# A change to a kernel

A Trainium2 kernel in raw Bass. Each change is traced through the code before it is run; then its result is given, and at the end why.

## The inputs

From the reference program:

~~~python
kernel_name = 'mk_decoder_postln_d1_seqx_r8_d3d1ed'
~~~

The reference program's inputs, by name, type and shape:

~~~text
x: float32 [64, 64, 256]
ctx_2048: float32 [64, 64, 256]
L0_attn_qkv_w: float32 [768, 256]
L0_attn_qkv_b: float32 [768]
L0_attn_out_w: float32 [256, 256]
L0_attn_out_b: float32 [256]
L0_attn_alibi_slopes: float32 [16]
L0_xattn_Wh: float32 [2, 128, 128]
L0_xattn_wg_w: float32 [256, 256]
L0_xattn_wo_w: float32 [256, 256]
L0_xattn_gn_gamma: float32 [256]
L0_xattn_gn_beta: float32 [256]
L0_ffn_gate_w: float32 [64, 256]
L0_ffn_experts_w1: float32 [64, 176, 256]
L0_ffn_experts_w2: float32 [64, 256, 176]
L0_ffn_shared_gate_up: float32 [704, 256]
L0_ffn_shared_down: float32 [256, 352]
~~~

## The kernel

This version passes the check below. Parts that the changes do not touch are left out, as marked.

~~~python
from contextlib import ExitStack
import math
import numpy as np
import concourse.bass as bass
from concourse import mybir
F32 = mybir.dt.float32
BF16 = mybir.dt.bfloat16
I32 = mybir.dt.int32
U32 = mybir.dt.uint32
ACT = mybir.ActivationFunctionType
ALU = mybir.AluOpType
AX = mybir.AxisListType.X
P = 128
B, S, D = 64, 64, 256
T = B * S
NT = T // P
# ... lines 17 to 19 left out
E, I, K = 64, 176, 6
# ... lines 21 to 33 left out
ORD = NT + 1
# ... lines 35 to 37 left out
PER_TILE = {"pt_ready": 2, "pt_evac": 2, "w1_copied": 4, "w2_copied": 4, "h_ready": 2, "gu_ready": 2, "uplace_done": 2, "page_steps": len(PAGE)}
IM = 128
IR = I - IM
IQ = 64
W1 = 2 * (IM + IQ)
UW = W1 + 2 * D
QUAD_CREDIT = {"ux_evac": 4, "silu_done": 5, "y_evac": 6}
CREDIT = 6
def decoder_layer(nc, a, out):
    listd = nc.dram_tensor("expert_rows", ((BLOCKS + 1) * P, ROW), F32, kind="Internal").ap()
    yd = nc.dram_tensor("expert_results", (T * K, D), F32, kind="Internal").ap()
    with ExitStack() as ctx:
        def sb(name, shape, dt=F32):
            return ctx.enter_context(nc.sbuf_tensor(name, shape, dt))
        sems = {}
        def sem(name):
            if name not in sems:
                sems[name] = ctx.enter_context(nc.semaphore(name))
            return sems[name]
        def ev(name, t):
            n = PER_TILE.get(name, 1)
            return sem(name), (t + 1 + CREDIT) * n
        def paged(step, t):
            return sem("page_steps"), (t + CREDIT) * len(PAGE) + PAGE.index(step) + 1
        def clipped(name, t):
            return ev(name, min(t, NT - 1) if isinstance(t, int) else t)
        def half(name, t, h):
            return sem(name), (t + CREDIT) * 2 + h + 1
        def credit(eng, *names):
            for name in names:
                eng.sem_inc(sem(name), QUAD_CREDIT.get(name, CREDIT) * PER_TILE.get(name, 1))
        def drain(lags, ways, since, until=None):
            deep = -(-max(l for l, _ in lags) // ways) * ways
            for s in range(NT + since, NT + (deep if until is None else until)):
                for l, f in lags:
                    if 0 <= s - l < NT:
                        f((s - l) // ways, (s - l) % ways)
        def tiles(eng, lags, ways=2, until=None):
            deep = -(-max(l for l, _ in lags) // ways) * ways
            for s in range(deep):
                for l, f in lags:
                    if s - l >= 0:
                        f((s - l) // ways, (s - l) % ways)
            with eng.Fori(0, (NT - deep) // ways) as i:
                for r in range(ways):
# ... lines 83 to 88 stand in the diff
            return sem(name), q + 1 + QUAD_CREDIT[name]
        def quads(eng, lags, looked_up=(), table=None, per=1, top=1 << 12):
            deep = 4
            looped = eng.value_load(looped_n[0:1, 0:1], min_val=T * K // P // 8 - deep // 2, max_val=BLOCKS // 8 - deep // 2)
            def words_of(q):
                return [eng.value_load(table[0:1, bass.ds(q * per + v, 1)], min_val=0, max_val=top - 1) for v in range(per)]
            def run(k_of, wanted, words=None, then=None):
                for s in range(2):
                    of_lag = {l: words[l][s] for l in words} if words else {}
                    for n, (l, f) in enumerate(lags):
                        if wanted(s - l):
                            k, u = k_of(s - l), (s - l) % 2
                            if f in looked_up:
                                if l not in of_lag:
                                    of_lag[l] = words_of(2 * k + u)
                                f(k, u, *of_lag[l])
                            else:
                                f(k, u)
                        if n == 0 and then is not None:
                            then(s)
            for g in range(deep // 2):
                run(lambda x: (x + 2 * g) // 2, lambda x: x + 2 * g >= 0)
            ahead = {}
            for l in sorted({l for l, f in lags if f in looked_up}):
                ahead[l] = []
                for n in range(2 * per):
                    reg = eng.alloc_register()
                    ahead[l].append(reg)
                    eng.reg_load(reg, table[0:1, (deep - l) * per + n:(deep - l) * per + n + 1])
            with eng.Fori(0, looped) as i:
                if looked_up:
                    words = {l: [[eng.snap(ahead[l][r * per + v], min_val=0, max_val=top - 1) for v in range(per)]
                                 for r in range(2)] for l in ahead}
                    def load_ahead(s):
                        for l in ahead:
                            for n in range(s * per, (s + 1) * per):
                                eng.reg_load(ahead[l][n], table[0:1, bass.ds(i * (2 * per) + (deep - l + 2) * per + n, 1)])
                    run(lambda x: i + (deep + x) // 2, lambda x: True, words, load_ahead)
                else:
                    run(lambda x: i + (deep + x) // 2, lambda x: True)
            for g in range(deep // 2):
                run(lambda x: looped + (deep + x + 2 * g) // 2, lambda x: x + 2 * g < 0)
        consts = {}
        def const(name, src, shape, dt=F32):
            consts[name] = (sb("c_" + name, shape, dt), src)
# ... lines 134 to 160 left out
        places = const("places", a["places"], [P, NT, K])
# ... lines 162 to 172 left out
        xall = sb("xall", [P, NT, D])
        arena = sb("arena", [P, NT * 2 * P + 10816])
# ... lines 175 to 181 left out
        xtall = part([NT, 2, P])
# ... lines 183 to 196 left out
        for name in ("ln1", "gn", "ln2", "ln3"):
# ... lines 198 to 200 left out
        shift = {(name, u): (sb(f"{name}_nm{u}", [P, 1]), sb(f"{name}_sh{u}", [P, 1]))
                 for name in ("ln1", "gn", "ln2", "ln3") for u in range(2)}
        for u in range(2):
            ln["ln3", 2 + u] = ln["gn", u]
            shift["ln3", 2 + u] = shift["gn", u]
# ... lines 206 to 225 left out
        wsum, winv = (sb(n, [P, NT]) for n in ("wsum", "winv"))
        weights = sb("weights", [P, NT, K])
        pair_ve, pair_nm, pair_rs, pair_sh = ([sb(f"pair_{n}{u}", [P, 2]) for u in range(2)] for n in ("ve", "nm", "rs", "sh"))
        fill, after, offset, need, jump, base, place, current = (
            sb(n, [P, E]) for n in ("fill", "after", "offset", "need", "jump", "base", "place", "current"))
        pages = [sb(f"pages{u}", [P, E]) for u in range(2)]
        taken_now, kept_pages = (sb(n, [P, E]) for n in ("taken_now", "kept_pages"))
        hits, hit_pages = (part([NT, NT])[0:E] for i in range(2))
# ... lines 234 to 239 left out
        taken_of, is_taken, count_of, nth = (spare[1][0:E, i * NT:(i + 1) * NT] for i in range(4))
        page_list, starts = (spare[1][0:E, 4 * NT + i * ORD:4 * NT + (i + 1) * ORD] for i in range(2))
        pages_of = spare[1][0:E, 4 * NT + 2 * ORD:4 * NT + 2 * ORD + E]
        cum_t = spare[1][0:E, 4 * NT + 2 * ORD + E:4 * NT + 2 * ORD + E + 1]
# ... lines 244 to 268 left out
        x_used[0] = NT * 2 * P
# ... lines 270 to 295 left out
        ps_taken = psum[0:E, 4, 0:NT]
# ... lines 297 to 319 left out
        def two(stage):
            return lambda k, u: stage(2 * k + u // 2, u % 2)
# ... lines 322 to 333 left out
        def _(sp):
# ... lines 335 to 343 left out
            def fill(k, u):
# ... lines 345 to 347 left out
                if isinstance(k, int) and 2 <= 2 * k + u < 6:
# ... lines 349 to 354 left out
            tiles(sp, [(0, load_a), (0, fill), (6, load_b)])
# ... lines 356 to 359 left out
            sp.wait_ge(*ev("s_ready", NT - 1))
            tiles(sp, [(0, load_c)], ways=4)
            prime(sp, "out_st0", "out_st1", "out_st2", "out_st3")
            sp.wait_ge(*ev("zw_ready", NT - 1))
# ... lines 364 to 405 left out
            tiles(sp, [(0, load_e)], ways=4)
        @block.tensor
        def _(pe):
# ... lines 409 to 413 left out
            def project_v(k, u):
# ... lines 415 to 418 left out
                if isinstance(t, int) and t == 1:
# ... lines 420 to 440 left out
            def prob_transpose(h):
                def stage(k, u):
                    t = 2 * k + u
                    if h == 0:
                        pe.wait_ge(*ev("exp_done", t))
                    pe.wait_ge(*half("pt_evac", t + h - 1, 1 - h))
                    for g in range(4):
                        g2 = 4 * h + g
                        q = pe.transpose(ps_pt[:, g, :], prob[u][:, 2 * g2:2 * g2 + 2, :]
                                         .rearrange("p a s -> p (a s)"), ident[:])
                    q.then_inc(sem("pt_ready"), 1)
                return stage
# ... lines 453 to 460 left out
            def scores(k, u):
# ... lines 462 to 466 left out
                if not isinstance(t, int) or t > 6:
# ... lines 468 to 502 left out
            def b_mix(k, u):
# ... lines 504 to 506 left out
                if isinstance(t, int) and t == 0:
# ... lines 508 to 522 left out
            tiles(pe, [(0, project_v), (0, project_qk), (7, b_scores), (5, b_transpose), (1, prob_transpose(0)), (6, b_mix),
                       (3, out_project), (0, scores), (1, prob_transpose(1)), (2, out_transpose), (1, attend)])
            pe.wait_ge(*ev("ln1_sum", NT - 1))
            pe.wait_ge(sem("late_consts"), n_late)
            pe.wait_ge(*ev("a_kept", NT - 1))
# ... lines 528 to 531 left out
            def c_z_gate(k, u):
                t = 4 * k + u
                pe.wait_ge(*ld("cn_ld", k, u))
                pe.wait_ge(*ev("w_evac", t - 1))
# ... lines 536 to 541 left out
                q.then_inc(sem("zw_ready"), 1)
            def c_out(k, u):
                t = 2 * k + u
                pe.wait_ge(*ev("z_evac", t))
                pe.wait_ge(*ev("gn_done", t - 1))
                for h in range(RH):
                    q = pe.matmul(ps_co[:, h * P:(h + 1) * P], zt[u][:, h, :], wh[:, h, :], start=True, stop=True)
                q.then_inc(sem("co_ready"), 1)
            def c_transpose(k, u):
                t = 2 * k + u
                pe.wait_ge(*ev("gn_done", t))
                pe.wait_ge(*ev("yt_done", t - 1))
                for c in range(2):
                    q = pe.transpose(ps_ct[:, c, :], ln["gn", u][5][:, c * P:(c + 1) * P], ident[:])
                q.then_inc(sem("ct_ready"), 1)
            def c_project(k, u):
                t = 2 * k + u
                pe.wait_ge(*ev("gt_done", t))
                pe.wait_ge(*ev("xsh_done", t - 4))
                for c in range(2):
                    q = pe.matmul(ps_cr, gt[u][:, c, :], wo[:, c, :], start=c == 0, stop=c == 1)
                q.then_inc(sem("cr_ready"), 1)
            def x2_transpose(k, u):
                t = 4 * k + u
                pe.wait_ge(*ev("ln2_done", t))
                pe.wait_ge(*ev("x2t_evac", t - 1))
                for c in range(2):
                    q = pe.transpose(ps_x2t[:, c, :], row[u][:, c * P:(c + 1) * P], ident[:])
                q.then_inc(sem("x2t_ready"), 1)
            def router(k, u):
                t = 2 * k + u
                pe.wait_ge(*ev("x2t_evac", t))
                pe.wait_ge(*ev("rank_read", t - 1))
                for c in range(2):
                    q = pe.matmul(ps_lg, x2t[u][:, c, :], wgate[:, c, :], start=c == 0, stop=c == 1)
                q.then_inc(sem("lg_ready"), 1)
            def ranks(k, u):
                t = 2 * k + u
                pe.wait_ge(*ev("mask_done", t))
                for ps, w in ((ps_before, tri), (ps_total, ones)):
                    q = pe.matmul(ps, w[:], chosen[u][:], start=True, stop=True)
                q.then_inc(sem("rank_ready"), 1)
            def shared_up(g):
                ps = (ps_g, ps_u)[g]
                def stage(k, u):
# ... lines 587 to 592 stand in the diff
                            col = g * SH + SE[m]
                            q = pe.matmul(ps[:, m, :], sgu[:, c, col:col + P], x2t[u][:, c, :],
                                          start=c == 0, stop=c == 1)
                    q.then_inc(sem("gu_ready"), 1)
                return stage
            def shared_down(k, u):
                t = 2 * k + u
                pe.wait_ge(*ev("sh_done", t))
                pe.wait_ge(*ev("xsh_done", t - 1))
                pe.wait_ge(*clipped("ln2_sum", t + 3))
# ... lines 603 to 626 stand in the diff
                q = 2 * k + u
                pe.wait_ge(*quad("silu_done", q))
                pe.wait_ge(*quad("y_evac", q - 1))
                pe.wait_ge(*ev("w2_copied", q))
                for v in range(4):
                    pe.matmul(ps_uy[:, v, :], uhm[:, 4 * u + v, :], uw[:, 4 * u + v, 2 * (IM + IQ) + D:UW],
                              start=True, stop=False)
                for v in range(4):
                    own = slice(v % 2 * IQ, v % 2 * IQ + IR)
                    m = pe.matmul(ps_uy[:, v, :], uhr[own, 2 * u + v // 2, :], uw[own, 4 * u + v, 2 * (IM + IQ):2 * (IM + IQ) + D],
                                  start=False, stop=True)
                m.then_inc(sem("y_ready"), 1)
            def b_up(k, u):
                q = 2 * k + u
                pe.wait_ge(*quad("ux_evac", q))
                pe.wait_ge(*quad("silu_done", q - 1))
                pe.wait_ge(*ev("w1_copied", q))
                for j in range(2):
                    for c in range(2):
                        for h in range(2):
                            v = 2 * j + h
                            m = pe.matmul(ps_hr[h * IQ:(h + 1) * IQ, j * P:(j + 1) * P],
                                          uw[:, 4 * u + v, c * (IM + IQ) + IM:(c + 1) * (IM + IQ)],
                                          uxt[:, 8 * u + 2 * v + c, :], start=c == 0, stop=c == 1)
                m.then_inc(sem("h_ready"), 1)
                for v in range(4):
                    for c in range(2):
                        m = pe.matmul(ps_hm[:, v * P:(v + 1) * P], uw[:, 4 * u + v, c * (IM + IQ):c * (IM + IQ) + IM],
                                      uxt[:, 8 * u + 2 * v + c, :], start=c == 0, stop=c == 1)
                m.then_inc(sem("h_ready"), 1)
            def b_x_t(k, u):
                q = 2 * k + u
                pe.wait_ge(sem(f"ur_ld{u}"), 64 * (k + 1))
                pe.wait_ge(*quad("ux_evac", q - 1))
                for v in range(4):
                    for c in range(2):
                        m = pe.transpose(ps_ux[:, v // 2, (2 * (v % 2) + c) * P:(2 * (v % 2) + c + 1) * P],
                                         ur[:, 4 * u + v, c * P:(c + 1) * P], ident[:])
                m.then_inc(sem("ux_ready"), 1)
            quads(pe, [(1, b_x_t), (4, b_down), (2, b_up)])
        @block.scalar
        def _(act):
            load_consts(act, "qkv_consts", qkv_consts[1:])
            load_consts(act, "bias_consts", bias_consts)
            act.preload_act_table(ACT.Exp)
            credit(act, "v_evac", "ln1_done", "gn_done", "ln2_done", "ln3_done", "q_evac", "exp_done", "pt_evac", "ot_evac", "xbt_evac", "z_evac", "w_evac", "yt_done",
                   "x2t_evac", "lg_evac", "ntop_done", "wexp_done", "tope_done", "th_done",
# ... lines 674 to 678 left out
            def load_xt(k, u):
                t = 2 * k + u
                if not isinstance(t, int) or t >= 2:
# ... lines 682 to 703 left out
            def pt_evac(h):
                def stage(k, u):
                    t = 2 * k + u
                    if h == 0:
                        act.wait_ge(*ev("o_ready", t - 2))
                    act.wait_ge(*half("pt_ready", t, h))
                    act.activation(pt[u][:, 4 * h:4 * h + 4, :], ps_pt, ACT.Copy).then_inc(sem("pt_evac"), 1)
                return stage
            def v_evac(k, u):
# ... lines 713 to 715 left out
                if isinstance(t, int) and t == 1:
# ... lines 717 to 735 left out
            tiles(act, [(2, v_evac), (3, exps), (2, q_evac), (7, xbt_evac), (3, pt_evac(0)), (0, load_xt), (6, apply1),
                        (3, pt_evac(1)), (4, ot_evac)])
            act.wait_ge(sem("late_consts"), n_late)
            def z_evac(k, u):
# ... lines 740 to 742 left out
                act.activation(zt[u][:], ps_z, ACT.Copy).then_inc(sem("z_evac"), 1)
            def w_evac(k, u):
# ... lines 745 to 747 left out
                act.activation(wt[u][:], ps_w, ACT.Relu).then_inc(sem("w_evac"), 1)
            def group_apply(k, u):
                t = 2 * k + u
                act.wait_ge(*ev("ct_ready", t - 2))
                act.wait_ge(*ev("pair_done", t))
                act.activation(ln["gn", u][5][:], ps_co, ACT.Identity, bias=pair_sh[u][:, 0:1],
                               scale=pair_rs[u][:, 0:1]).then_inc(sem("gn_done"), 1)
            def apply2(k, u):
                t = 4 * k + u
                act.wait_ge(*ev("scattered", t - 4))
                act.wait_ge(*ev("xsh_done", t - 4))
                act.activation(row[u][:, D + K:ROW], slot(places, t), ACT.Copy)
                act.wait_ge(*ev("pair_done", t + 2))
                own = u % 2
                act.activation(row[u][:, 0:D], ln["ln2", u % 2][0][:], ACT.Identity, bias=pair_sh[own][:, 1:2],
                               scale=pair_rs[own][:, 1:2]).then_inc(sem("ln2_done"), 1)
            def scale_shift(k, u):
                t = 2 * k + u
                act.wait_ge(*ev("ct_ready", t))
                act.wait_ge(*ev("gt_done", t - 2))
                for c in range(2):
                    q = act.activation(yt[u][:, c, :], ps_ct[:, c, :], ACT.Identity, bias=beta[:, c:c + 1],
                                       scale=gamma[:, c:c + 1])
                q.then_inc(sem("yt_done"), 1)
            def x2t_evac(k, u):
                t = 2 * k + u
                act.wait_ge(*ev("x2t_ready", t))
                act.wait_ge(*ev("gu_ready", t - 2))
                act.activation(x2t[u][:], ps_x2t, ACT.Copy).then_inc(sem("x2t_evac"), 1)
            def lg_evac(k, u):
                t = 2 * k + u
                act.wait_ge(*ev("lg_ready", t))
                act.wait_ge(*ev("rest_done", t - 2))
                act.activation(lg[u][:, 0:E], ps_lg, ACT.Copy).then_inc(sem("lg_evac"), 1)
            def top6_negative(k, u):
                t = 2 * k + u
                act.wait_ge(*ev("top_done", t))
                act.wait_ge(*ev("wexp_done", t - 2))
                act.activation(ntop[u][:], top[u][:, 0:1], ACT.Copy, scale=-1.0).then_inc(sem("ntop_done"), 1)
            def w_exp(k, u):
                t = 2 * k + u
                act.wait_ge(*ev("ntop_done", t))
                act.activation(slot(weights, t), top[u][:, 0:K], ACT.Exp, bias=ntop[u][:],
                               accum_out=wsum[:, bass.ds(t, 1)]).then_inc(sem("wexp_done"), 1)
            def top6_float(k, u):
                t = 4 * k + u
                act.wait_ge(*ev("topi_done", t))
                act.activation(row[u][:, D:D + K], topi[u % 2][:, 0:K], ACT.Copy).then_inc(sem("tope_done"), 1)
            def th_g(k, u):
                t = 2 * k + u
# ... lines 798 to 806 stand in the diff
            def load_rows(k, u, *pages_of_two):
                q = 2 * k + u
                act.wait_ge(*ev("ux_ready", q - 2))
                act.wait_ge(*ev("uplace_done", q - 2))
                settle(act)
                for v in range(4):
                    word = pages_of_two[v // 2]
                    page = word >> 8 if v % 2 else word & 255
                    act.dma_start(ur[:, 4 * u + v, :], listd[bass.ds(page * P, P), :]).then_inc(sem(f"ur_ld{u}"), 16)
            def y_evac(k, u):
                act.wait_ge(*ev("y_ready", 2 * k + u))
                act.wait_ge(sem(f"y_out{u}"), 64 * k + 16)
                act.activation(uy[:, 4 * u:4 * u + 2, :], ps_uy[:, 0:2, :], ACT.Copy)
                act.activation(uy[:, 4 * u + 2:4 * u + 4, :], ps_uy[:, 2:4, :], ACT.Copy).then_inc(sem("y_evac"), 1)
            def silu(k, u):
                q = 2 * k + u
                act.wait_ge(*ev("y_ready", q - 2))
                act.wait_ge(*half("h_ready", q, 0))
                act.activation(uhr[:, 2 * u:2 * u + 2, :], ps_hr.rearrange("p (b n) -> p b n", b=2), ACT.Silu)
                act.wait_ge(*half("h_ready", q, 1))
                act.activation(uhm[:, 4 * u:4 * u + 4, :], ps_hm.rearrange("p (b n) -> p b n", b=4), ACT.Silu)\
                   .then_inc(sem("silu_done"), 1)
            quads(act, [(0, load_rows), (4, y_evac), (2, silu)], (load_rows,), order, 2, 1 << 16)
            def apply3(k, u):
                act.wait_ge(*stored("out_st", k, u))
                norm_apply("ln3", 4 * k + u, u, ln["ln3", u][0][:])
            def store_e(k, u):
                t = 4 * k + u
                act.wait_ge(*ev("ln3_done", t))
                act.dma_start(out[rows(t), :], ln["ln3", u][5][:]).then_inc(sem(f"out_st{u}"), 16)
            tiles(act, [(0, apply3), (0, store_e)], ways=4)
            for u in range(4):
                act.wait_ge(sem(f"out_st{u}"), 16 * (NT // 4 + 1))
        @block.gpsimd
        def _(pool):
            pool.memset(eps[:, 0:1], LN_EPS).then_inc(sem("pool_const"), 1)
            pool.memset(eps[:, 1:2], GN_EPS).then_inc(sem("pool_const"), 1)
            pool.memset(mhalf[:], -0.5).then_inc(sem("pool_const"), 1)
            pool.memset(minus[:], -1.0).then_inc(sem("pool_const"), 1)
            for h in range(2):
                pool.dma_start(junk[0:1, 12 + h:13 + h], a["ident"][0:1, h:h + 1]).then_inc(sem(f"y_out{h}"), 16)
            pool.wait_ge(sem("pool_const"), 4)
            credit(pool, "xnb_done", "ln1_rstd", "ln3_rstd", "scattered", "ln1_var", "ln3_var", "ln1_pow", "ln3_pow",
                   "pair_pow")
            pool.wait_ge(sem("first_consts"), n_first)
            def rstd(name, col, ways=2):
                def stage(k, u):
                    t = ways * k + u
                    _, _, mv, ve, rs, _ = ln[name, u]
                    pool.wait_ge(*ev(name + "_mv", t))
                    pool.tensor_tensor(ve[:], mv[:, 1:2], eps[:, col:col + 1], ALU.add).then_inc(sem(name + "_var"), 1)
                    pool.wait_ge(*ev(name + "_var", t))
                    pool.wait_ge(*ev(name + "_done", t - ways))
                    pool.tensor_tensor(rs[:], ve[:], mhalf[:], ALU.pow)
                    nm, sh_ = shift[name, u]
                    pool.tensor_tensor(nm[:], mv[:, 0:1], minus[:], ALU.mult).then_inc(sem(name + "_pow"), 1)
                    pool.wait_ge(*ev(name + "_pow", t))
                    pool.tensor_tensor(sh_[:], nm[:], rs[:], ALU.mult).then_inc(sem(name + "_rstd"), 1)
                return stage
# ... lines 866 to 870 left out
            tiles(pool, [(0, add_bias), (2, rstd("ln1", 0))])
            pool.wait_ge(sem("filled"), 16 * 2 * NT)
# ... lines 873 to 881 left out
            def scatter(k, u):
                t = 4 * k + u
                if isinstance(t, int) and NT - 4 <= t <= NT - 3:
# ... lines 885 to 895 left out
            tiles(pool, [(1, pair), (5, scatter), (6, scatter_end)], ways=4)
# ... lines 897 to 906 left out
            tiles(pool, [(0, rstd("ln3", 0, 4))], ways=4)
        @block.vector
        def _(dve):
# ... lines 910 to 920 left out
            credit(dve, "k_evac", "s_read", "max_done", "centred", "rinv_done", "o_norm", "ln1_sum",
# ... lines 922 to 924 left out
                   "rank_read", "dest_done", "sg_done", "sh_done", "xsh_done", "xb_kept", "a_kept", "ux_evac", "w1_copied", "w2_copied",
# ... lines 926 to 933 left out
            def norm_stats(name, t, u, src, ways=2):
                norm_sums(name, t, u, src)
                norm_mean(name, t, u, ways)
            def norm_sums(name, t, u, src):
                dve.bn_stats(ln[name, u][1][:], src).then_inc(sem(name + "_stat"), 1)
            def norm_mean(name, t, u, ways=2):
                _, st, mv, _, _, _ = ln[name, u]
                dve.wait_ge(*ev(name + "_stat", t))
                dve.wait_ge(*ev(name + "_done", t - ways))
# ... lines 943 to 999 left out
            def keep_a(k, u):
# ... lines 1001 to 1003 left out
                if isinstance(t, int) and t == 0:
# ... lines 1005 to 1007 left out
            tiles(dve, [(0, k_evac), (7, keep_a), (6, mxt_evac), (0, softmax), (3, residual1), (1, o_inverse), (3, sums1), (1, o_norm),
# ... lines 1009 to 1034 left out
            def pair_in(name, col, ahead):
                def stage(k, u):
                    t = 4 * k + u
                    own = (u + ahead) % 2
                    mv = ln[name, u % 2][2]
                    dve.wait_ge(*ev(name + "_mv", t))
                    dve.wait_ge(*ev("pair_pow", t + ahead - 2))
                    dve.tensor_scalar(pair_ve[own][:, col:col + 1], mv[:, 1:2], (GN_EPS, LN_EPS)[col], None, ALU.add)\
                       .then_inc(sem(name + "_ve"), 1)
                    dve.wait_ge(*ev("pair_done", t + ahead - 2))
                    dve.tensor_scalar(pair_nm[own][:, col:col + 1], mv[:, 0:1], -1.0, None, ALU.mult)\
                       .then_inc(sem(name + "_nm"), 1)
                return stage
# ... lines 1048 to 1052 left out
            def pair_shift(k, u):
                pair_product(4 * k + u, u % 2)
            def group_sums(k, u):
                t = 2 * k + u
                dve.wait_ge(*ev("co_ready", t))
                norm_sums("gn", t, u, ps_co)
            def group_mean(k, u):
                norm_mean("gn", 2 * k + u, u)
            def gated(k, u):
                t = 2 * k + u
                dve.wait_ge(*ev("yt_done", t))
                dve.wait_ge(*ev("w_evac", t))
                dve.wait_ge(*ev("cr_ready", t - 2))
                dve.tensor_tensor(gt[u][:], yt[u][:], wt[u][:], ALU.mult).then_inc(sem("gt_done"), 1)
            def residual2(k, u):
                t = 2 * k + u
                r = ln["ln2", u][0]
# ... lines 1070 to 1072 left out
            def sums2(k, u):
                t = 2 * k + u
                dve.wait_ge(*ev("ln2_sum", t))
                norm_sums("ln2", t, u, ln["ln2", u][0][:])
            def mean2(k, u):
                norm_mean("ln2", 2 * k + u, u)
            def top6(k, u):
                t = 2 * k + u
                dve.wait_ge(*ev("lg_evac", t))
                dve.wait_ge(*ev("wexp_done", t - 2))
                settle(dve)
                dve.max(top[u][:], lg[u][:, 0:E]).then_inc(sem("top_done"), 1)
            def top6_only(k, u):
# ... lines 1086 to 1088 left out
            def top6_index(k, u):
# ... lines 1090 to 1093 left out
            def top6_out(k, u):
# ... lines 1095 to 1098 left out
            def top6_mask(k, u):
# ... lines 1100 to 1103 left out
            def page_offsets(k, u):
# ... lines 1105 to 1109 left out
            def page_need(k, u):
                dve.wait_ge(*ev("rank_read", 2 * k + u))
                dve.tensor_scalar(need[:], after[:], float(P), float(P), ALU.is_gt, ALU.mult).then_inc(sem("page_steps"), 1)
            def page_start(k, u):
# ... lines 1114 to 1116 left out
            def page_filled(k, u):
                dve.tensor_tensor(fill[:], after[:], need[:], ALU.subtract).then_inc(sem("page_steps"), 1)
            def page_beyond(k, u):
                if isinstance(k, int) and NT - 3 <= 2 * k + u <= NT - 2:
                    pair_product(2 * k + u + 3, (u + 1) % 2)
                dve.wait_ge(*paged("start", 2 * k + u))
                dve.scalar_tensor_tensor(jump[:], offset[:], float(CHOSEN + P), pages[u][:], ALU.is_ge, ALU.mult)                   .then_inc(sem("page_steps"), 1)
            def page_taken(k, u):
                t = 2 * k + u
                dve.scalar_tensor_tensor(taken_now[:], after[:], float(P), pages[u][:], ALU.is_gt, ALU.mult)\
                   .then_inc(sem("page_steps"), 1)
            def page_base(k, u):
                t = 2 * k + u
                dve.wait_ge(*paged("beyond", t))
                dve.scalar_tensor_tensor(base[:], current[:], float(P), jump[:], ALU.add, ALU.max).then_inc(sem("page_steps"), 1)
            def page_place(k, u):
                dve.wait_ge(*paged("base", 2 * k + u))
                dve.tensor_tensor(place[:], offset[:], base[:], ALU.add).then_inc(sem("page_steps"), 1)
            def page_moved(k, u):
                t = 2 * k + u
                dve.wait_ge(*paged("taken", t))
                dve.tensor_tensor(current[:], current[:], taken_now[:], ALU.max).then_inc(sem("page_steps"), 1)
            def page_kept(k, u):
                t = 2 * k + u
                dve.wait_ge(*paged("taken", t))
                dve.scalar_tensor_tensor(kept_pages[:], taken_now[:], ident[:, bass.ds(t, 1)], kept_pages[:], ALU.mult, ALU.add)\
                   .then_inc(sem("page_steps"), 1)
            def page_top(k, u):
                dve.wait_ge(*paged("place", 2 * k + u))
                settle(dve)
                dve.max(top_place[:], place[:]).then_inc(sem("page_steps"), 1)
            def destinations(k, u):
                t = 4 * k + u
                dve.wait_ge(*paged("top", t))
                dve.wait_ge(*ev("scattered", t - 4))
                dve.tensor_scalar(dest[u][:], top_place[:, 0:K], float(-CHOSEN - P), None, ALU.add).then_inc(sem("dest_done"), 1)
            def shared_gate(k, u):
                t = 2 * k + u
                dve.wait_ge(*ev("th_done", t))
                dve.wait_ge(*ev("sh_done", t - 2))
                dve.scalar_tensor_tensor(sg[u], th[u], 1.0, ps_g, ALU.add, ALU.mult).then_inc(sem("sg_done"), 1)
            def shared_mul(k, u):
                t = 2 * k + u
                dve.wait_ge(*ev("sg_done", t))
                dve.wait_ge(*ev("gu_ready", t))
                dve.wait_ge(*ev("sd_ready", t - 2))
                dve.scalar_tensor_tensor(sh[u], sg[u], 0.5, ps_u, ALU.mult, ALU.mult).then_inc(sem("sh_done"), 1)
            def add_shared(k, u):
                t = 4 * k + u
# ... lines 1166 to 1180 stand in the diff
                q.then_inc(sem("tab"), 1)
                dve.wait_ge(sem("tab"), steps[0])
            dve.wait_ge(sem("taken_ready"), 1)
            done(dve.tensor_copy(taken_of, ps_taken))
            done(dve.tensor_scalar(is_taken, taken_of, 0.0, None, ALU.is_gt))
            done(dve.tensor_tensor_scan(count_of, ones_f[0:E, 0:NT], is_taken, 0.0, ALU.mult, ALU.add))
            dve.tensor_scalar(pages_of, count_of[:, NT - 1:NT].to_broadcast([E, E]), 1.0, None, ALU.add)\
               .then_inc(sem("pages_done"), 1)
            done(dve.tensor_tensor(nth, count_of, is_taken, ALU.mult))
            dve.wait_ge(sem("pages_done"), 1)
            dve.wait_ge(sem("cum_ready"), 1)
            done(dve.tensor_copy(starts, ps_start[:, 0:ORD]))
            done(dve.tensor_tensor(cum_t, starts[:, 0:1], pages_of[:, 0:1], ALU.add))
            done(dve.tensor_scalar(before_b, iota_b[0:E, :], cum_t, None, ALU.is_ge))
            dve.scalar_tensor_tensor(own_b, iota_b[0:E, :], starts[:, 0:1], before_b, ALU.is_ge, ALU.subtract)\
               .then_inc(sem("own_b_done"), 1)
            done(dve.tensor_tensor(hits, iota_e[0:E, 1:ORD].unsqueeze(2).to_broadcast([E, NT, NT]),
                                   nth.unsqueeze(1).to_broadcast([E, NT, NT]), ALU.is_equal))
            done(dve.tensor_tensor(hit_pages, hits, taken_of.unsqueeze(1).to_broadcast([E, NT, NT]), ALU.mult))
            done(dve.tensor_reduce(page_list[:, 1:ORD], hit_pages, AX, ALU.add))
            dve.tensor_scalar(page_list[:, 1:ORD], page_list[:, 1:ORD], float(-SPARE * P), None, ALU.add)\
               .then_inc(sem("page_list_done"), 1)
            dve.tensor_scalar(page_list[:, 0:1], iota_p[0:E, 0:1], float(P), float(-SPARE * P), ALU.mult, ALU.add)\
               .then_inc(sem("page_list_done"), 1)
            dve.wait_ge(sem("first_ready"), 1)
            done(dve.tensor_tensor(within, iota_b[0:ORD, :], ps_first, ALU.subtract))
            done(dve.tensor_copy(first[:], ps_cum[0:1, :]))
            done(dve.tensor_scalar(quarter[:, 0:1], ps_cum[0:1, E:E + 1], 7.0, None, ALU.add))
            done(dve.tensor_scalar(units_n[:], quarter[:, 0:1], 3, None, ALU.arith_shift_right))
            done(dve.tensor_scalar(looped_n[:], units_n[:], -2.0, None, ALU.add))
            dve.wait_ge(sem("page_ready"), 1)
            dve.scalar_tensor_tensor(found, within, iota_p[0:ORD, 0:1], ps_page, ALU.is_equal, ALU.mult)\
               .then_inc(sem("found_done"), 1)
            done(dve.tensor_scalar(of_block, ps_exp, float(E - 1), None, ALU.min))
            done(dve.memset(packed_f[:], 0.0))
            dve.wait_ge(sem("order_ready"), 1)
            done(dve.tensor_scalar(order_f[:], ps_order[0:1, :], 1.0 / P, float(SPARE), ALU.mult, ALU.add))
            by_two = order_f[:].rearrange("p (g f) -> p f g", f=2)
            done(dve.scalar_tensor_tensor(order[:], by_two[:, 1, :], 256.0, by_two[:, 0, :], ALU.mult, ALU.add))
            dve.sem_inc(sem("tables"), 1)
            of_group = of_block[0:1, :].rearrange("p (g f) -> p f g", f=4)
            for f in (3, 2, 1):
                done(dve.tensor_tensor(steps_f[:], of_group[:, f, :], of_group[:, 0, :], ALU.subtract))
# ... lines 1224 to 1232 stand in the diff
                dve.wait_ge(*half("h_ready", q - 2, 1))
                for b in range(2):
                    m = dve.tensor_copy(uxt[:, 8 * u + 4 * b:8 * u + 4 * b + 4, :],
                                        ps_ux[:, b, :].rearrange("p (c n) -> p c n", c=4))
                m.then_inc(sem("ux_evac"), 1)
            def place_match(k, u):
                q = 2 * k + u
                dve.wait_ge(sem(f"ur_ld{u}"), 64 * (k + 1))
                dve.wait_ge(*half("uplace_done", q - 1, 1))
                dve.tensor_tensor(umatch[:], ur[:, 4 * u:4 * u + 4, D:D + K],
                                  of_block[:, bass.ds(4 * q, 4)].unsqueeze(2).to_broadcast([P, 4, K]), ALU.is_equal)\
                   .then_inc(sem("uplace_done"), 1)
            def place_mul(k, u):
                q = 2 * k + u
                dve.wait_ge(*half("uplace_done", q, 0))
                dve.wait_ge(*ev("uplaces_done", q - 1))
                dve.tensor_tensor(uplace[:], umatch[:], ur[:, 4 * u:4 * u + 4, D + K:ROW], ALU.mult)\
                   .then_inc(sem("uplace_done"), 1)
            kept = [[dve.alloc_register(f"kept{u}{v}") for v in range(4)] for u in range(2)]
            def copy_up(k, u, group):
                experts = [dve.snap(expert_of(group, v), min_val=0, max_val=E - 1) for v in range(4)]
                dve.wait_ge(*half("h_ready", 2 * k + u - 2, 1))
                dve.wait_ge(sem("w1_ld"), 16 * experts[3] + 16)
                for v, e in enumerate(experts):
                    dve.tensor_copy(uw[:, 4 * u + v, 0:W1], ring1[:, bass.ds(e & (WS1 - 1), 1), :].rearrange("p a n -> p (a n)"))\
                       .then_inc(sem("w1_copied"), 1)
                    dve.reg_mov(kept[u][v], e)
            def copy_up_later(k, u, group):
                if not (u == 0 and isinstance(k, int) and k == 0):
                    copy_up(k, u, group)
            copy_up(0, 0, dve.value_load(packed[0:1, 0:1], min_val=0, max_val=(1 << 12) - 1))
            def copy_down(k, u):
                experts = [dve.snap(reg, min_val=0, max_val=E - 1) for reg in kept[u]]
                dve.wait_ge(*ev("y_ready", 2 * k + u - 2))
                dve.wait_ge(sem("w2_ld"), 16 * experts[3] + 16)
                for v, e in enumerate(experts):
                    dve.tensor_copy(uw[:, 4 * u + v, W1:UW], ring2[:, bass.ds(e & (WS2 - 1), 1), :].rearrange("p a n -> p (a n)"))\
                       .then_inc(sem("w2_copied"), 1)
            def place_sum(k, u):
                q = 2 * k + u
                dve.wait_ge(*ev("uplace_done", q))
                dve.wait_ge(*ev("udest_done", q - 2))
                dve.tensor_reduce(uplace_s[u][:], uplace[:], AX, ALU.add).then_inc(sem("uplaces_done"), 1)
            def place_int(k, u):
                dve.wait_ge(*ev("uplaces_done", 2 * k + u))
# ... lines 1278 to 1282 left out
            def add_slot(j):
                def stage(k, u):
                    t = 4 * k + u
                    r = ln["ln3", u][0]
                    if j == 0:
                        dve.wait_ge(*ld("y6_ld", k, u))
                        dve.wait_ge(*ev("ln3_done", t - 4))
                    else:
                        dve.wait_ge(sem(f"e_chain{u % 2}"), (K - 1) * (2 * k + u // 2) + j)
                    dve.scalar_tensor_tensor(r[:], y6[u][:, j, :], weights[:, bass.ds(t, 1), j:j + 1]
                                             .rearrange("p a k -> p (a k)"), r[:] if j else slot(xall, t),
                                             ALU.mult, ALU.add)\
                       .then_inc(sem(f"e_chain{u % 2}" if j < K - 1 else "ln3_sum"), 1)
                return stage
# ... lines 1297 to 1301 left out
            tiles(dve, [(2, sums3), (0, add_slot(0)), (1, add_slot(3)), (2, mean3), (0, add_slot(1)), (1, add_slot(4)),
                        (0, add_slot(2)), (1, add_slot(5))], ways=4)
def _shape_constants():
# ... lines 1305 to 1312 left out
    tok = np.arange(NT)[None, :, None] * P + p[:, None, None]
# ... lines 1314 to 1368 left out
~~~

## The check

Each version is built for the chip and then run in the instruction-level simulator with its race detector on. The run must end, and the outputs must be finite and agree with the reference within bounds. A version can fail by a data race, a semaphore race, a deadlock, NaN or inf, wrong values, a read of memory that it has not written, or a refusal by the build. The simulator fills memory that was never written with NaN and refuses most reads of bytes that still belong to an earlier tile.

## Change 1, to the kernel above

~~~diff
--- before.py
+++ after.py
@@ -83,6 +83,11 @@
                     for l, f in lags:
                         f(i + (deep + r - l) // ways, (r - l) % ways)
             drain(lags, ways, 0, until)
+        def but_last(f):
+            def stage(k, u):
+                if not (isinstance(k, int) and 2 * k + u == NT - 1):
+                    f(k, u)
+            return stage
         def expert_of(group, v):
             return (group & (E - 1)) + ((group >> (4 + 2 * v)) & 3) if v else group & (E - 1)
         def quad(name, q):
@@ -587,6 +592,8 @@
                     t = 2 * k + u
                     if g == 0:
                         pe.wait_ge(*ev("x2t_evac", t))
+                        pe.wait_ge(*ev("sg_done", t - 1))
+                    else:
                         pe.wait_ge(*ev("sh_done", t - 1))
                     for m in range(SC):
                         for c in range(2):
@@ -603,24 +610,25 @@
                 for m in range(SC):
                     q = pe.matmul(ps_sd, sh[u][:, m, :], sdn[:, m, :], start=m == 0, stop=m == SC - 1)
                 q.then_inc(sem("sd_ready"), 1)
-            joined = [(0, c_z_gate), (4, two(ranks)), (0, two(c_out)), (2, two(c_project)), (1, two(c_transpose)), (3, x2_transpose),
-                      (4, two(shared_up(0))), (3, two(router)), (4, two(shared_up(1))),
-                      (5, two(shared_down))]
-            tiles(pe, joined, 4, until=4)
+            tiles(pe, [(0, c_z_gate), (4, two(ranks)), (2, two(c_project)), (3, x2_transpose), (0, two(c_out)),
+                       (1, two(c_transpose)), (3, two(router)), (4, two(but_last(shared_up(0)))), (5, two(shared_down)),
+                       (4, two(but_last(shared_up(1))))], 4, until=4)
             pe.wait_ge(*paged("kept", NT - 1))
             pe.matmul(ps_taken, kept_pages[:], ident[:, 0:NT], start=True, stop=True).then_inc(sem("taken_ready"), 1)
             pe.wait_ge(sem("pages_done"), 1)
             pe.matmul(ps_start, tri_f[0:E, 0:E], pages_of, start=True, stop=True)
             pe.matmul(ps_cum, pages_of, tri_f[0:E, 0:E + 1], start=True, stop=True).then_inc(sem("cum_ready"), 1)
+            shared_up(0)((NT - 1) // 2, (NT - 1) % 2)
             pe.wait_ge(sem("own_b_done"), 1)
             for h in range(2):
                 pe.matmul(ps_exp[h * E:(h + 1) * E, :], ones_f[0:E, :], before_b, start=True, stop=True)
             pe.matmul(ps_first, starts, own_b, start=True, stop=True).then_inc(sem("first_ready"), 1)
+            shared_up(1)((NT - 1) // 2, (NT - 1) % 2)
             pe.wait_ge(sem("page_list_done"), 2)
             pe.matmul(ps_page, page_list, own_b, start=True, stop=True).then_inc(sem("page_ready"), 1)
             pe.wait_ge(sem("found_done"), 1)
             pe.matmul(ps_order, ones_f[0:ORD, :], found, start=True, stop=True).then_inc(sem("order_ready"), 1)
-            drain(joined, 4, 4)
+            shared_down((NT - 1) // 2, (NT - 1) % 2)
             pe.wait_ge(*ev("xsh_done", NT - 1))
             pe.wait_ge(sem("tables"), 1)
             def b_down(k, u):
@@ -798,9 +806,9 @@
                 act.wait_ge(*half("gu_ready", t, 0))
                 act.wait_ge(*ev("sg_done", t - 2))
                 act.activation(th[u], ps_g, ACT.Tanh, scale=0.5).then_inc(sem("th_done"), 1)
-            tiles(act, [(4, two(top6_negative)), (0, two(z_evac)), (4, two(w_exp)), (4, top6_float), (0, two(w_evac)),
-                        (1, two(group_apply)), (3, apply2), (1, two(scale_shift)), (3, two(x2t_evac)), (3, two(lg_evac)),
-                        (4, two(th_g))], ways=4)
+            tiles(act, [(3, apply2), (0, two(z_evac)), (1, two(group_apply)), (4, two(top6_negative)), (3, two(x2t_evac)),
+                        (4, top6_float), (0, two(w_evac)), (1, two(scale_shift)), (3, two(lg_evac)), (4, two(th_g)),
+                        (4, two(w_exp))], ways=4)
             act.preload_act_table(ACT.Silu)
             act.wait_ge(sem("tables"), 1)
             act.wait_ge(*ev("scattered", NT - 1))
@@ -1166,15 +1174,14 @@
                 dve.wait_ge(*ev("sd_ready", t))
                 dve.wait_ge(*ev("ln2_done", t))
                 dve.tensor_tensor(slot(xall, t), ps_sd, row[u][:, 0:D], ALU.add).then_inc(sem("xsh_done"), 1)
-            joined = [(5, two(shared_gate)), (6, add_shared), (5, two(shared_mul)), (4, two(page_offsets)),
-                        (4, two(page_need)), (4, two(page_start)), (4, two(page_filled)), (1, pair_shift),
-                        (4, two(page_beyond)), (4, two(page_taken)), (4, two(page_base)), (4, two(page_place)),
-                        (4, two(page_moved)), (4, two(page_kept)), (4, two(page_top)), (0, two(group_sums)),
-                        (2, two(residual2)), (4, destinations), (0, two(group_mean)), (2, two(sums2)),
-                        (0, pair_in("gn", 0, 0)), (2, two(mean2)), (1, two(gated)), (2, pair_in("ln2", 1, 2)),
-                        (3, two(top6)), (3, two(top6_only)), (3, two(top6_index)), (3, two(top6_out)),
-                        (3, two(top6_mask))]
-            tiles(dve, joined, 4, until=4)
+            tiles(dve, [(1, pair_shift), (6, add_shared), (5, two(shared_gate)), (4, two(page_offsets)),
+                        (4, two(page_need)), (4, two(page_start)), (5, two(shared_mul)), (4, two(page_filled)),
+                        (4, two(page_beyond)), (4, two(page_taken)), (2, two(residual2)), (4, two(page_base)),
+                        (2, two(sums2)), (4, two(page_place)), (2, two(mean2)), (0, two(group_sums)),
+                        (2, pair_in("ln2", 1, 2)), (0, two(group_mean)), (4, two(page_moved)), (4, two(page_kept)),
+                        (4, two(page_top)), (0, pair_in("gn", 0, 0)), (3, two(top6)), (4, destinations),
+                        (3, two(top6_only)), (3, two(top6_index)), (3, two(top6_out)), (1, two(gated)),
+                        (3, two(top6_mask))], 4, until=4)
             steps = [0]
             def done(q):
                 steps[0] += 1
@@ -1224,9 +1231,13 @@
                 done(dve.scalar_tensor_tensor(packed_f[:], packed_f[:], 4.0, steps_f[:], ALU.mult, ALU.add))
             done(dve.scalar_tensor_tensor(packed_f[:], packed_f[:], float(E), of_group[:, 0, :], ALU.mult, ALU.add))
             done(dve.tensor_copy(packed[:], packed_f[:]))
-            drain(joined, 4, 4)
+            add_shared((NT - 2) // 4, (NT - 2) % 4)
+            shared_gate((NT - 1) // 2, (NT - 1) % 2)
+            shared_mul((NT - 1) // 2, (NT - 1) % 2)
+            dve.wait_ge(*ev("wexp_done", NT - 1))
             done(dve.reciprocal(winv[:], wsum[:]))
             done(dve.tensor_tensor(weights[:], weights[:], winv[:].unsqueeze(2).to_broadcast([P, NT, K]), ALU.mult))
+            add_shared((NT - 1) // 4, (NT - 1) % 4)
             def ux_evac(k, u):
                 q = 2 * k + u
                 dve.wait_ge(*ev("ux_ready", q))
~~~

### Trace

1. Hunks in order.
 - `but_last(f)`: skips t = NT-1 when k is a Python int.
 - `shared_up`: g=0 now waits `sg_done` t-1; g=1 waits `sh_done` t-1 (ps_g, ps_u).
 - PE list reordered. `shared_up(0)`, `shared_up(1)` and `shared_down` for t=31 are placed by hand among the table matmuls.
 - ACT list reordered; `w_exp` is now last.
 - DVE list reordered.
 - DVE tail: `drain(joined, 4, 4)` becomes explicit calls plus a wait on `wexp_done`; the last `add_shared` follows the weights.

2. Trip counts, with NT = 32. PE max lag 5 and DVE max lag 6 give deep 8: s = 0..7 unrolled, six loop trips, then drain s = 32..35. ACT max lag 4 gives deep 4, seven trips, drain s = 32..35. `two` maps (k,u) to t = 4k+u.
 - PE reaches `shared_down` t=30 at s=35, and `shared_up` would reach 31, which `but_last` drops. Drain calls have int k, and loop calls never reach 31. The manual `(15, 1)` gives t=31 for up0, up1 and down, each once.
 - DVE stops at `add_shared` 29 and `shared_gate`/`shared_mul` 30. The manual calls are add 30 (k=7,u=2), gate 31, mul 31, add 31 (k=7,u=3).
 Every tile is done exactly once.

3. Is the weaker wait in `shared_up` enough? ps_g is read by `th_g` and by `shared_gate`, and the gate waits `th_done`. So `sg_done` t-1 covers both readers. ps_u is read only by `shared_mul`, covered by `sh_done` t-1. Could PE writing ps_g now meet DVE reading ps_u in one bank? The Trainium skill's PSUM page makes that a collision. The earlier code already let `th_g` start on `half("gu_ready", t, 0)` while up1 wrote ps_u, so the two had to be in separate banks. `gu_ready` still alternates up0(t), up1(t), so the half counts (t+6)*2+1 and +2 hold. Closed.

4. Does the reorder deadlock? At step s:
 - PE: z_gate(s) needs w_evac(s-1). ranks(s-4) needs mask(s-4), the end of DVE step s-1. c_project(s-2) needs gt_done(s-2) from DVE s-1 and xsh_done(s-6), second on DVE at s, whose sd_ready(s-6) is PE s-1.
 - x2_transpose(s-3) needs ACT's first item, apply2, which needs pair_done(s-1), DVE's first item, fed by the pool from DVE s-1.
 - c_out(s) needs z_evac(s) and gn_done(s-1), ACT items two and three. c_transpose follows.
 - router(s-3) needs x2t_evac(s-3) (its gu_ready s-5 is PE s-1) and rank_read(s-4), DVE page_offsets, which needs ranks, already issued.
 - up0 needs sg_done(s-5), DVE third. down(s-5) needs sh_done(s-5), xsh_done(s-6) and ln2_sum(s-2). residual2 precedes group_sums on DVE and needs c_project, issued earlier.
 - DVE group_sums(s) needs c_out(s); top6(s-3) needs lg_evac after router; gated(s-1) needs scale_shift after c_transpose.
 - ACT th_g(s-4) needs up0; w_exp(s-4) needs ntop_done. Moving w_exp last satisfies top6's wexp_done(s-5), which is ACT step s-1.
 Each wait points to an earlier step or an item already reachable. No cycle.

5. PSUM reuse. ps_sd and ps_cr appear to hand a bank over: `shared_down` waits `clipped("ln2_sum", t + 3)`, and `c_project` waits `xsh_done` t-4. These waits are explicit, and the new PE list keeps `c_project` before `shared_down`, the order they need.

6. DVE read-after-write without waits: does interleaving break the page chain? The page stages keep their relative order, so `PAGE.index` counts hold. base waits beyond, place waits base, moved and kept wait taken, top waits place, destinations waits top. More instructions between them only add distance. The bodies of page_offsets and page_start are left out.

7. `pair_in("ln2")` now precedes `pair_in("gn")`. Could the pool's `pair` wait on only one? Its lines are left out. For pair 0 the ln2 counter is met by credit alone, so a gn wait is needed; from pair 2 the old order put ln2 last, so an ln2 wait is needed too. With both, the order does not matter. The special pairs 32 and 33 are used in `page_beyond` at s=33 and 34; their ln2 inputs come at DVE s=32 and 33. They arrive in time.

8. Tail. ACT at s=35 blocks in th_g(31) until PE's up0(31), after `cum_ready`. Does DVE need ACT's w_exp(31) before `pages_done`? top6(31) needs only wexp_done 29, and top6_float(31) precedes th_g for the pool's scatter. up0(31) needs sg_done 30 and up1(31) needs sh_done 30, both issued at DVE s=35 before the tables. DVE gate(31) then needs th_done 31, available. shared_down(31) needs sh_done 31 and xsh_done 30, both issued on DVE before it waits for sd_ready 31 in add_shared(31). No hang.

9. Weights. Formerly th_done 31 implied w_exp(31) through ACT order; that implication is gone. The added `dve.wait_ge(*ev("wexp_done", NT - 1))`, value 38, stands before reciprocal reads wsum. It also covers weights. Closed.

10. Longer lives: x2t[1], sgu and ps_g/ps_u now stay in use into the tables. ps_g and ps_u were already read after the tables, so their data cannot overlap table outputs. Does `spare[1]` cover x2t? It needs at least 4*32 + 2*33 + 64 + 1 = 259 columns, more than x2t's 256. ACT's `load_rows` and PE's own quad work wait for `tables`, which follows order_ready and so up1(31). The arena layout and SP's expert loads are left out; the printed lines show no overlap.

11. Weighing. The riskiest new access is the normalisation of weights against the late w_exp(31), closed by the new wait. Next is shared_up(31) inside the table section, closed by sg_done and sh_done 30 and the `tables` ordering. What remains is unseen aliasing. The forecast is a pass.

Verdict before the run: it passes the check (chance of passing: 77 in 100).

### Result

The version passed the check.

## Why change 1 passed

A near version failed with a data race:

~~~text
RaceCondition: Single-core race (core 0)
READ(wsum) without proper synchronization with prior op WRITE(wsum) which is Activation instruction #805, but this READ is only synchronized with Activation instructions through #804.
Prior Instruction I-3942 : ACT Activation wait:S[ntop_done]>=38 out=[dt.float32@weights_set+186:[[192, 128], [1, 6]], dt.float32@wsum_set+31:[[32, 128], [1, 1]]] in=[dt.float32@top1_set:[[8, 128], [1, 6]], dt.float32@ntop1_set:[[1, 128], [1, 1]], 1, 0] func=ActivationFunctionType.Exp  update:S[wexp_done]++1
Current Instruction I-7091 : DVE Reciprocal out=[dt.float32@winv_set:[[32, 128], [1, 32]]] in=[dt.float32@wsum_set:[[32, 128], [1, 32]]]  update:S[tab]++1
~~~

From that version to this one:

~~~diff
--- before.py
+++ after.py
@@ -1235,4 +1235,5 @@
             shared_gate((NT - 1) // 2, (NT - 1) % 2)
             shared_mul((NT - 1) // 2, (NT - 1) % 2)
+            dve.wait_ge(*ev("wexp_done", NT - 1))
             done(dve.reciprocal(winv[:], wsum[:]))
             done(dve.tensor_tensor(weights[:], weights[:], winv[:].unsqueeze(2).to_broadcast([P, NT, K]), ALU.mult))
~~~

The place most easily broken is the normalisation of the routing weights. `dve.reciprocal(winv[:], wsum[:])` reads all 32 columns of `wsum`, and column 31 is the `accum_out` of `w_exp` for t = 31. The change moves `(4, two(w_exp))` behind `(4, two(th_g))` in the ACT list. Before that, `w_exp` stood earlier in the step, so the `th_done` wait in `shared_gate` for t = 31 also covered it: the Trainium skill states that ACT's queue is strict FIFO. After the move that wait reaches no further than `th_g` for t = 31, which leaves out `w_exp` for t = 31.

The near version lacks `dve.wait_ge(*ev("wexp_done", NT - 1))`. Its message names the pair: I-3942, Activation #805, writes `wsum_set+31` and `weights_set+186` (31 * 6 = 186), and I-7091 is the Reciprocal. DVE was synchronised only through #804, likely `th_g` for t = 31, the item just before `w_exp` in the drain.

The added line waits for (31 + 1 + 6) * 1 = 38 on the semaphore that I-3942 increments. It covers the `wsum` read and the `weights` multiply that follows. The deciding rule, that a read must be properly synchronised with another engine's prior write of the same bytes, comes from the message. The wait and the list order come from the code.

The trace in hindsight. The forecast was right. Step 9 decided it: it saw that `th_done` at t = 31 no longer implies `w_exp`, computed 38, and closed the read with the added wait. The near version's message confirms that exact pair.

The trip counts, lags, semaphore values and the 259 columns recount as written.

Steps 5, 6, 7 and 10 rest partly on left-out lines: the bank shared by `ps_sd` and `ps_cr`, the bodies of `page_offsets` and `page_start`, the pool's `pair`, and the arena layout with the shape of `x2t`. The pass settles these for the simulator only; the chip is not run.

When a reorder on one engine's queue moves an instruction behind the one whose semaphore a consumer waits on, look for every later read that was ordered only through that wait, the last tile included, and check that it now has a wait reaching the moved instruction, such as one on that instruction's own semaphore.
